# A change to a kernel

A Trainium2 kernel in raw Bass. Each change is traced through the code before it is run; then its result is given, and at the end why.

## The inputs

The reference program's inputs, by name, type and shape:

~~~text
x: float32 [32, 128, 128]
ctx_1024: float32 [32, 128, 128]
g_xattn: float32 [1]
g_ffn: float32 [1]
L0_xattn_W_q: float32 [16, 128, 8]
L0_xattn_W_k: float32 [16, 128, 8]
L0_xattn_W_v: float32 [16, 128, 8]
L0_xattn_W_o: float32 [128, 128]
L0_xattn_b_o: float32 [128]
L0_ffn_W1: float32 [512, 128]
L0_ffn_b1: float32 [512]
L0_ffn_W2: float32 [128, 512]
L0_ffn_b2: float32 [128]
~~~

## The kernel

This version passes the check below.

~~~python
from contextlib import ExitStack
import concourse.bass as bass
from concourse import mybir
P = 128
D = 128
B = 32
H = 16
DK = D // H
FF = 4 * D
FC = FF // P
NPART = 3
PROD = NPART * NPART * DK
MROW = 96
QUAD = 4
UNITS = H // QUAD
PAIRS = H // 2
VW = 2 * DK + 1
BODY = 6
LEAD, LAG = 5, 4
RING = 6
FIRST = LAG + 1
LOOPS = (B - LEAD - 1 - FIRST) // BODY
LAST = FIRST + LOOPS * BODY
GROUP = 4
GROUPS = B // GROUP
CTX = 3
XFIRST, XNEXT = 2, 8
LN_EPS = 1e-5
TWO_ONES = 1 + 0x3F80 / 2 ** 23
ALU = mybir.AluOpType
ACT = mybir.ActivationFunctionType
AX = mybir.AxisListType
F32 = mybir.dt.float32
BF16 = mybir.dt.bfloat16
assert BODY % RING == 0 and BODY % (2 * CTX) == 0 and B % CTX == CTX - 1
def entry(T, m):
    return m if isinstance(T, int) else T * BODY + m
def live(T, m):
    return not isinstance(T, int) or 0 <= m < B
def steps(T, m, per=1, part=None):
    part = per if part is None else part
    if isinstance(T, int):
        return 0 if m < 0 else per * m + part if m < B else per * B
    assert per * m + part > 0
    return T * (BODY * per) + (per * m + part)
def after(eng, sem, T, m, per=1, part=None):
    value = steps(T, m, per, part)
    if not isinstance(value, int) or value > 0:
        eng.wait_ge(sem, value)
def transfers(T, m, ring, per=1):
    if isinstance(T, int):
        return 0 if m < 0 else 16 * per * (m // ring + 1)
    assert m // ring + 1 > 0
    return T * (16 * per * (BODY // ring)) + 16 * per * (m // ring + 1)
def landed(eng, sems, T, m, per=1):
    value = transfers(T, m, len(sems), per)
    if not isinstance(value, int) or value > 0:
        eng.wait_ge(sems[m % len(sems)], value)
def periods(eng, period):
    for n in range(-LEAD - 1, FIRST):
        period(0, n)
    with eng.Fori(0, LOOPS) as T:
        for n in range(FIRST, FIRST + BODY):
            period(T, n)
    for n in range(LAST, B + LAG):
        period(0, n)
def build(nc, x, ctxT, W_attn, W_ffn, gates, biases, out, part_dram):
    with ExitStack() as es:
        def sb(name, shape, dt=F32):
            return es.enter_context(nc.sbuf_tensor(name, shape, dt))
        def ps(name, shape, dt=F32):
            return es.enter_context(nc.psum_tensor(name, shape, dt))
        def sem(name):
            return es.enter_context(nc.semaphore(name))
        xs = sb("xs", [P, B, D])
        ctx_sb = sb("ctx_sb", [D, 2 * CTX, P])
        x2T = sb("x2T", [D, B * P])
        w_attn = sb("w_attn", [D, 4, D])
        wq, wk, wv, wo = (w_attn[:, i] for i in range(4))
        w_ffn = sb("w_ffn", [P, 2 * FF + FC])
        w1, w2, b1_sb = w_ffn[:, 0:FF], w_ffn[:, FF:2 * FF], w_ffn[:, 2 * FF:]
        tern = sb("tern", [P, 2, FF])
        wsum = sb("wsum", [P, 2])
        wscale = sb("wscale", [P, 3, 2])
        gate = sb("gate", [P, 2])
        tgate = sb("tgate", [P, 2])
        brow = sb("brow", [1, 2 * D])
        brest = sb("brest", [1, 2, 2 * D])
        bsplit = sb("bsplit", [1, NPART, 2 * D], BF16)
        bparts = sb("bparts", [NPART, 2 * D], BF16)
        ones3 = sb("ones3", [NPART, P], BF16)
        ones = sb("ones", [P, P])
        ident = sb("ident", [P, P])
        identb = sb("identb", [P, P], BF16)
        mhalf = sb("mhalf", [P, 1])
        st1 = sb("st1", [P, 2, 6])
        mv1 = sb("mv1", [P, 2, 2])
        nv1 = sb("nv1", [P, 2, 2])
        rs1 = sb("rs1", [P, 2])
        xh = sb("xh", [P, 2, D])
        xhT = sb("xhT", [D, 2, P])
        parts = sb("parts", [P, 2, 2, NPART, P], BF16)
        rest = sb("rest", [P, 2, 2, P])
        qa = sb("qa", [P, RING, H, P], BF16)
        ka = sb("ka", [P, RING, H, P], BF16)
        va = sb("va", [P, RING, PAIRS, VW])
        nmax = sb("nmax", [P, 2, H])
        nrest = sb("nrest", [P, 2, 2, H])
        npart = sb("npart", [P, 2, P // H, H], BF16)
        zeros = sb("zeros", [P, 2 * P])
        nT = sb("nT", [NPART * H, 2, P], BF16)
        probs = sb("probs", [P, 2, UNITS, QUAD * P])
        oT = sb("oT", [P, 2, 4 * P])
        rden = sb("rden", [P, 2, H])
        on = sb("on", [P, 2, D])
        onT = sb("onT", [D, 2, P])
        x2 = sb("x2", [P, 2, D])
        st2 = sb("st2", [P, 2, 6])
        mv2 = sb("mv2", [P, 2, 2])
        nv2 = sb("nv2", [P, 2, 2])
        rs2 = sb("rs2", [P, 2])
        xh2 = sb("xh2", [P, 2, D])
        hT = sb("hT", [P, 2, FC, GROUP * P])
        res = sb("res", [P, 2, GROUP, D])
        pS = [ps(f"pS{i}", [P, QUAD * P]) for i in range(2)]
        pT = [ps(f"pT{i}", [P, QUAD * P]) for i in range(2)]
        pO = ps("pO", [P, 4 * P])
        pR = ps("pR", [P, 4 * P])
        pA = ps("pA", [P, 4 * P])
        pB = ps("pB", [P, 4 * P])
        pAb = pA[:, :].bitcast(BF16)
        hbank = [pS[0], pS[1], pT[0], pT[1]]
        ybank = [pO, pR]
        x_in = [sem(f"x_in{i}") for i in range(3)]
        ctx_in = [sem(f"ctx_in{i}") for i in range(2)]
        proj_in, w_in, small_in, bias_in = sem("proj_in"), sem("w_in"), sem("small_in"), sem("bias_in")
        parts_stored = [sem(f"parts_stored{i}") for i in range(3)]
        aug_loaded = [sem(f"aug_loaded{i}") for i in range(RING)]
        max_loaded = [sem(f"max_loaded{i}") for i in range(2)]
        out_stored = [sem(f"out_stored{i}") for i in range(2)]
        ident_zero, ident_made, identb_made, consts_made = (
            sem("ident_zero"), sem("ident_made"), sem("identb_made"), sem("consts_made"))
        q_pad, k_pad = sem("q_pad"), sem("k_pad")
        va_made, pO_made = sem("va_made"), sem("pO_made")
        gates_made, bias_step, bias_split = sem("gates_made"), sem("bias_step"), sem("bias_split")
        wsum_made, wtotal_made, wstep, w_made = sem("wsum_made"), sem("wtotal_made"), sem("wstep"), sem("w_made")
        scored, keyed, pv_done = sem("scored"), sem("keyed"), sem("pv_done")
        o_turned, on_turned, wo_done = sem("o_turned"), sem("on_turned"), sem("wo_done")
        max_turned, xh_turned, projected, xh2_turned = sem("max_turned"), sem("xh_turned"), sem("projected"), sem("xh2_turned")
        reduced, bn1_done, mv1_done, stats1 = sem("reduced"), sem("bn1_done"), sem("mv1_done"), sem("stats1")
        xh_made, rest_made, rden_made, on_made = sem("xh_made"), sem("rest_made"), sem("rden_made"), sem("on_made")
        x2_made, bn2_done, mv2_done, stats2 = sem("x2_made"), sem("bn2_done"), sem("mv2_done"), sem("stats2")
        exped, max_copied, o_copied, on_copied = sem("exped"), sem("max_copied"), sem("o_copied"), sem("on_copied")
        xh_copied, v_copied, first_made, x2_kept, xh2_copied = (
            sem("xh_copied"), sem("v_copied"), sem("first_made"), sem("x2_kept"), sem("xh2_copied"))
        nsplit, max_split, rs1_made, mid_made, parts_made, rs2_made, xh2_made = (
            sem("nsplit"), sem("max_split"), sem("rs1_made"), sem("mid_made"), sem("parts_made"), sem("rs2_made"),
            sem("xh2_made"))
        hidden, gelued, y_done, res_made = sem("hidden"), sem("gelued"), sem("y_done"), sem("res_made")
        x_dram = x.rearrange("b s d -> s b d")
        out_dram = out.rearrange("(g b) s d -> g s b d", b=GROUP)
        block = es.enter_context(nc.Block())
        @block.sync
        def _(sp):
            def load_context(T, m):
                after(sp, projected, T, m - CTX - 1)
                first, group = max(m, 0), (m + 1) // CTX
                slot = (first + 1) % (2 * CTX)
                count = m + CTX - first
                sp.dma_start(ctx_sb[:, slot:slot + count], ctxT[:, bass.ds(entry(T, first), count), :]
                             ).then_inc(ctx_in[group % 2], 16)
            edges = [0, XFIRST, XNEXT, B]
            for i in range(3):
                part = slice(edges[i], edges[i + 1])
                sp.dma_start(xs[:, part, :], x_dram[:, part, :]).then_inc(x_in[i], 16)
                if i < 2:
                    load_context(0, i * CTX - 1)
            def period(T, n):
                m = n + LEAD - 2
                if live(T, m):
                    if isinstance(T, int) and m < RING:
                        sp.wait_ge(q_pad, m + 1)
                        sp.wait_ge(k_pad, m + 1)
                    dslot = m % 3
                    landed(sp, parts_stored, T, m)
                    qsrc = part_dram[dslot, 0].rearrange("i (k h) s -> (i k) (h s)", k=DK)
                    ksrc = part_dram[dslot, 1].rearrange("j (k h) s -> k j (h s)", k=DK)
                    sp.dma_start(qa[0:PROD, m % RING], qsrc.unsqueeze(1).to_broadcast([NPART * DK, NPART, H * P])
                                 ).then_inc(aug_loaded[m % RING], 16)
                    for i in range(NPART):
                        rows = slice(i * NPART * DK, (i + 1) * NPART * DK)
                        sp.dma_start(ka[rows, m % RING], ksrc).then_inc(aug_loaded[m % RING], 16)
                m = n + 1
                if live(T, m):
                    after(sp, max_copied, T, m)
                    sp.dma_start(qa[MROW:MROW + NPART, m % RING], nT[:, m % 2]).then_inc(max_loaded[m % 2], 16)
                m = n + LEAD - 1
                if live(T, m):
                    after(sp, parts_made, T, m)
                    sp.dma_start(part_dram[m % 3].rearrange("w i r s -> r (w i) s"),
                                 parts[:, m % 2].rearrange("p w i s -> p (w i) s")).then_inc(parts_stored[m % 3], 16)
                if live(T, n + LEAD + CTX) and (n + LEAD) % CTX == CTX - 1 and n >= -LEAD:
                    load_context(T, n + LEAD + CTX)
                if isinstance(T, int) and n == -3:
                    sp.wait_ge(bias_split, 1)
                    sp.dma_start(bparts[:, :], bsplit[:, :, :]).then_inc(bias_in, 16)
            periods(sp, period)
            def store(T, g):
                group = g if isinstance(T, int) else T * 2 + g
                sp.wait_ge(res_made, group + 1)
                sp.dma_start(out_dram[group], res[:, g % 2]).then_inc(out_stored[g % 2], 16)
            with sp.Fori(0, GROUPS // 2) as T:
                for g in range(2):
                    store(T, g)
            for g in range(2):
                sp.wait_ge(out_stored[g], 16 * (GROUPS // 2))
        @block.gpsimd
        def _(pool):
            pool.memset(ident[:, :], 0.0).then_inc(ident_zero, 1)
            pool.wait_ge(ident_zero, 1)
            pool.affine_select(out=ident[:, :], in_=ident[:, :], compare_op=ALU.not_equal, fill=1.0, base=0,
                               pattern=[[-1, P]], channel_multiplier=1).then_inc(ident_made, 1)
            pool.memset(zeros[:, :], 0.0).then_inc(consts_made, 1)
            pool.memset(npart[:, :, :, :], 0.0).then_inc(consts_made, 1)
            pool.memset(mhalf[:, :], -0.5).then_inc(consts_made, 1)
            pool.wait_ge(consts_made, 3)
            def period(T, n):
                m = n + LEAD + 1
                if isinstance(T, int) and m < RING:
                    after(pool, rs1_made, T, m - 1)
                    pool.memset(qa[64:P, m].rearrange("p h s -> p (h s)").bitcast(F32), 0.0).then_inc(q_pad, 1)
                    pool.wait_ge(q_pad, m + 1)
                m = n + 1
                if live(T, m):
                    s = m % 2
                    after(pool, reduced, T, m, UNITS)
                    after(pool, max_turned, T, m - 2)
                    pool.tensor_tensor(npart[:, s, 0], nmax[:, s], zeros[:, 0:H], ALU.add).then_inc(nsplit, 1)
                    after(pool, nsplit, T, m, 4, 1)
                    pool.tensor_tensor(nrest[:, s, 0], nmax[:, s], npart[:, s, 0], ALU.subtract).then_inc(nsplit, 1)
                    after(pool, nsplit, T, m, 4, 2)
                    pool.tensor_tensor(npart[:, s, 1], nrest[:, s, 0], zeros[:, 0:H], ALU.add).then_inc(nsplit, 1)
                    after(pool, nsplit, T, m, 4, 3)
                    pool.tensor_tensor(npart[:, s, 2], nrest[:, s, 0], npart[:, s, 1], ALU.subtract
                                       ).then_inc(nsplit, 1)
                m = n + LEAD - 1
                s = m % 2
                if live(T, m):
                    after(pool, rest_made, T, m)
                    landed(pool, parts_stored, T, m - 2)
                    pool.tensor_tensor(parts[:, s, :, 1], rest[:, s], zeros[:, :].rearrange("p (w s) -> p w s", w=2),
                                       ALU.add).then_inc(mid_made, 1)
                k = n - 3
                if live(T, k):
                    after(pool, stats2, T, k)
                    pool.tensor_tensor(rs2[:, k % 2:k % 2 + 1], nv2[:, k % 2, 1:2], mhalf[:, :], ALU.pow
                                       ).then_inc(rs2_made, 1)
                    after(pool, rs2_made, T, k)
                if live(T, m):
                    after(pool, mid_made, T, m)
                    pool.tensor_tensor(parts[:, s, :, 2], rest[:, s], parts[:, s, :, 1], ALU.subtract
                                       ).then_inc(parts_made, 1)
                if live(T, k):
                    pool.tensor_scalar(xh2[:, k % 2], x2[:, k % 2], nv2[:, k % 2, 0:1], rs2[:, k % 2:k % 2 + 1],
                                       ALU.add, ALU.mult).then_inc(xh2_made, 1)
                m = n + LEAD + 1
                if live(T, m):
                    s = m % 2
                    after(pool, stats1, T, m)
                    pool.tensor_tensor(rs1[:, s:s + 1], nv1[:, s, 1:2], mhalf[:, :], ALU.pow).then_inc(rs1_made, 1)
            periods(pool, period)
        @block.scalar
        def _(act):
            act.dma_start(w_attn[:, :, :], W_attn).then_inc(proj_in, 16)
            act.dma_start(gate[:, :], gates.partition_broadcast(P)).then_inc(small_in, 16)
            act.dma_start(brow[:, :], biases).then_inc(small_in, 16)
            act.dma_start(w_ffn[:, :], W_ffn).then_inc(w_in, 16)
            act.wait_ge(small_in, 16 * 2)
            act.activation(tgate[:, :], gate[:, :], ACT.Tanh).then_inc(gates_made, 1)
            act.wait_ge(va_made, 1)
            def exp(T, n, u):
                if not live(T, n):
                    return
                after(act, keyed, T, n, UNITS, u + 1)
                after(act, pv_done, T, n - 2, 2, u // 2 + 1)
                act.activation(probs[:, n % 2, u], pT[u % 2][:, :], ACT.Exp, scale=float(DK) ** -0.5
                               ).then_inc(exped, 1)
            def period(T, n):
                exp(T, n - 1, 2)
                m = n - 2
                if live(T, m):
                    after(act, pv_done, T, m, 2)
                    after(act, o_turned, T, m - 2)
                    act.copy(oT[:, m % 2], pO[:, :]).then_inc(o_copied, 1)
                exp(T, n - 1, 3)
                m = n + 1
                if live(T, m):
                    s = m % 2
                    after(act, max_turned, T, m)
                    landed(act, max_loaded, T, m - 2)
                    act.copy(nT[:, s], pAb[0:NPART * H, 0:P]).then_inc(max_copied, 1)
                exp(T, n, 0)
                m = n - 4
                if live(T, m):
                    after(act, xh2_turned, T, m)
                    e = entry(T, m)
                    act.copy(x2T[:, bass.ds(e * P, P)], pB[:, 0:P]).then_inc(xh2_copied, 1)
                m = n + LEAD
                if live(T, m):
                    after(act, xh_turned, T, m)
                    act.copy(xhT[:, m % 2], pA[:, 0:P]).then_inc(xh_copied, 1)
                m = n - 3
                if live(T, m):
                    after(act, x2_made, T, m)
                    act.copy(xs[:, entry(T, m), :], x2[:, m % 2]).then_inc(x2_kept, 1)
                exp(T, n, 1)
                m = n - 2
                if live(T, m):
                    after(act, on_turned, T, m)
                    act.copy(onT[:, m % 2], pB[:, 0:P]).then_inc(on_copied, 1)
                m = n + LEAD
                if live(T, m):
                    after(act, projected, T, m)
                    stored_before(act, T, m)
                    act.copy(parts[:, m % 2, :, 0], pA[:, 0:2 * P].rearrange("p (w s) -> p w s", w=2)
                             ).then_inc(first_made, 1)
                    after(act, pv_done, T, m - RING, 2)
                    act.copy(va[:, m % RING, :, 0:2 * DK],
                             pA[:, 2 * P:3 * P].rearrange("p (j w) -> p j w", j=PAIRS)).then_inc(v_copied, 1)
            def stored_before(eng, T, m):
                landed(eng, parts_stored, T, m - 2)
            periods(act, period)
            def gelu(T, g):
                group = g if isinstance(T, int) else T * 2 + g
                for c in range(FC):
                    act.wait_ge(hidden, group * FC + (c + 1))
                    if not isinstance(T, int) or g >= 2:
                        act.wait_ge(y_done, group - 1)
                    act.activation(hT[:, g % 2, c], hbank[c][:, :], ACT.Gelu, bias=b1_sb[:, c:c + 1]
                                   ).then_inc(gelued, 1)
            gelu(0, 0)
            gelu(0, 1)
            with act.Fori(1, GROUPS // 2) as T:
                for g in range(2):
                    gelu(T, g)
        @block.vector
        def _(dve):
            dve.memset(ones3[:, :], 1.0).then_inc(identb_made, 1)
            dve.memset(va[:, :, :, :], 1.0).then_inc(va_made, 1)
            dve.wait_ge(ident_made, 1)
            dve.tensor_copy(identb[:, :], ident[:, :]).then_inc(identb_made, 1)
            def split_biases():
                dve.wait_ge(small_in, 16 * 2)
                dve.tensor_copy(bsplit[:, 0], brow[:, :]).then_inc(bias_step, 1)
                dve.wait_ge(bias_step, 1)
                dve.tensor_tensor(brest[:, 0], brow[:, :], bsplit[:, 0], ALU.subtract).then_inc(bias_step, 1)
                dve.wait_ge(bias_step, 2)
                dve.tensor_copy(bsplit[:, 1], brest[:, 0]).then_inc(bias_step, 1)
                dve.wait_ge(bias_step, 3)
                dve.tensor_tensor(bsplit[:, 2], brest[:, 0], bsplit[:, 1], ALU.subtract).then_inc(bias_split, 1)
            def weight_sums():
                dve.wait_ge(w_in, 16)
                dve.memset(ones[:, :], 1.0)
                dve.memset(pO[:, :], 0.0).then_inc(pO_made, 1)
                for i, w in enumerate((w1, w2)):
                    ins = dve.tensor_reduce(wsum[:, i:i + 1], w[:, :], AX.X, ALU.add, apply_absolute_value=True)
                ins.then_inc(wsum_made, 1)
            def ternary():
                dve.wait_ge(wtotal_made, 1)
                dve.tensor_scalar(wscale[:, 0], pR[:, 0:2], 1.0 / (D * FF), 1e-8, ALU.mult, ALU.max).then_inc(wstep, 1)
                dve.wait_ge(wstep, 1)
                dve.tensor_scalar(wscale[:, 1], wscale[:, 0], 0.5, None, ALU.mult).then_inc(wstep, 1)
                dve.tensor_scalar(wscale[:, 2], wscale[:, 0], -0.5, None, ALU.mult).then_inc(wstep, 1)
                dve.wait_ge(wstep, 3)
                for i, w in enumerate((w1, w2)):
                    step = 3 + 3 * i
                    dve.tensor_scalar(tern[:, 0], w[:, :], wscale[:, 1, i:i + 1], None, ALU.is_gt).then_inc(wstep, 1)
                    dve.wait_ge(wstep, step + 1)
                    dve.scalar_tensor_tensor(out=tern[:, 1], in0=w[:, :], scalar=wscale[:, 2, i:i + 1],
                                             in1=tern[:, 0], op0=ALU.is_lt, op1=ALU.subtract).then_inc(wstep, 1)
                    dve.wait_ge(wstep, step + 2)
                    dve.tensor_tensor(tern[:, 0], w[:, :], tern[:, 1], ALU.add).then_inc(wstep, 1)
                    dve.wait_ge(wstep, step + 3)
                    dve.tensor_tensor(w[:, :], w[:, :], tern[:, 0], ALU.subtract).then_inc(w_made, 1)
                    dve.wait_ge(w_made, i + 1)
            def row_max(T, m, u):
                if not live(T, m):
                    return
                after(dve, scored, T, m, UNITS, u + 1)
                if u == 0:
                    after(dve, nsplit, T, m - 2, 4)
                dve.tensor_reduce(nmax[:, m % 2, u * QUAD:(u + 1) * QUAD],
                                  pS[u % 2][:, :].rearrange("p (h s) -> p h s", h=QUAD), AX.X, ALU.max,
                                  negate=True).then_inc(reduced, 1)
            def statistics(T, k, m):
                if live(T, k):
                    dve.bn_aggr(mv2[:, k % 2], st2[:, k % 2]).then_inc(mv2_done, 1)
                if live(T, m):
                    dve.bn_aggr(mv1[:, m % 2], st1[:, m % 2]).then_inc(mv1_done, 1)
                for e, mv, nv, agg, done in ((k, mv2, nv2, mv2_done, stats2), (m, mv1, nv1, mv1_done, stats1)):
                    if live(T, e):
                        after(dve, agg, T, e)
                        dve.tensor_scalar(nv[:, e % 2, 0:1], mv[:, e % 2, 0:1], -1.0, None, ALU.mult)
                        dve.tensor_scalar(nv[:, e % 2, 1:2], mv[:, e % 2, 1:2], LN_EPS, None, ALU.add
                                          ).then_inc(done, 1)
            def period(T, n):
                m = n + LEAD + 1
                if isinstance(T, int) and m < RING:
                    dve.memset(ka[64:P, m].rearrange("p h s -> p (h s)").bitcast(F32), TWO_ONES).then_inc(k_pad, 1)
                row_max(T, n + 2, 0)
                m = n + LEAD - 1
                if live(T, m):
                    s = m % 2
                    after(dve, first_made, T, m)
                    after(dve, v_copied, T, m)
                    after(dve, parts_made, T, m - 2)
                    dve.tensor_tensor(rest[:, s], pA[:, 0:2 * P].rearrange("p (w s) -> p w s", w=2),
                                      parts[:, s, :, 0], ALU.subtract).then_inc(rest_made, 1)
                row_max(T, n + 2, 1)
                m = n + LEAD
                if live(T, m):
                    after(dve, rs1_made, T, m)
                    after(dve, xh_turned, T, m - 2)
                    dve.tensor_scalar(xh[:, m % 2], xs[:, entry(T, m), :], nv1[:, m % 2, 0:1], rs1[:, m % 2:m % 2 + 1],
                                      ALU.add, ALU.mult).then_inc(xh_made, 1)
                m = n - 3
                if live(T, m):
                    s = m % 2
                    if isinstance(T, int) and m == 0:
                        dve.wait_ge(gates_made, 1)
                    after(dve, wo_done, T, m)
                    after(dve, xh2_made, T, m - 2)
                    after(dve, x2_kept, T, m - 2)
                    dve.scalar_tensor_tensor(out=x2[:, s], in0=pB[:, 0:P], scalar=tgate[:, 0:1],
                                             in1=xs[:, entry(T, m), :], op0=ALU.mult, op1=ALU.add).then_inc(x2_made, 1)
                    after(dve, x2_made, T, m)
                    dve.bn_stats(st2[:, s], x2[:, s]).then_inc(bn2_done, 1)
                    after(dve, bn2_done, T, m)
                row_max(T, n + 2, 2)
                m = n - 2
                if live(T, m):
                    s = m % 2
                    after(dve, o_turned, T, m)
                    den = pR[:, :].rearrange("p (b c) -> p b c", b=2)[:, :, 2 * DK:2 * P]
                    den = den.rearrange("p b (r c) -> p b r c", r=2)[:, :, :, 0:97:32]
                    dve.reciprocal(rden[:, s].rearrange("p (b r j) -> p b r j", b=2, r=2), den).then_inc(rden_made, 1)
                    after(dve, rden_made, T, m)
                    dve.tensor_tensor(on[:, s].rearrange("p (h k) -> p h k", h=H),
                                      pR[:, :].rearrange("p (h c) -> p h c", h=H)[:, :, 0:DK],
                                      rden[:, s].unsqueeze(2).to_broadcast([P, H, DK]), ALU.mult
                                      ).then_inc(on_made, 1)
                m = n + LEAD + 1
                if live(T, m):
                    if isinstance(T, int) and m in (0, XFIRST, XNEXT):
                        dve.wait_ge(x_in[(0, XFIRST, XNEXT).index(m)], 16)
                    dve.bn_stats(st1[:, m % 2], xs[:, entry(T, m), :]).then_inc(bn1_done, 1)
                    after(dve, bn1_done, T, m)
                row_max(T, n + 2, 3)
                statistics(T, n - 3, n + LEAD + 1)
                if isinstance(T, int) and n == -4:
                    split_biases()
                    weight_sums()
                if isinstance(T, int) and n == -3:
                    ternary()
            periods(dve, period)
            def residual(T, g):
                group = g if isinstance(T, int) else T * 2 + g
                dve.wait_ge(y_done, group + 1)
                if not isinstance(T, int):
                    dve.wait_ge(out_stored[g], T * 16)
                dve.scalar_tensor_tensor(out=res[:, g], in0=ybank[g][:, :].rearrange("p (b d) -> p b d", b=GROUP),
                                         scalar=tgate[:, 1:2], in1=xs[:, bass.ds(group * GROUP, GROUP), :],
                                         op0=ALU.mult, op1=ALU.add).then_inc(res_made, 1)
            dve.wait_ge(x2_kept, B)
            residual(0, 0)
            residual(0, 1)
            with dve.Fori(1, GROUPS // 2) as T:
                for g in range(2):
                    residual(T, g)
        @block.tensor
        def _(pe):
            pe.wait_ge(ident_made, 1)
            pe.wait_ge(identb_made, 2)
            pe.wait_ge(proj_in, 16)
            def scores(T, n, u):
                if not live(T, n):
                    return
                if u == 0:
                    landed(pe, aug_loaded, T, n, 1 + NPART)
                after(pe, reduced, T, n if u >= 2 else n - 1, UNITS, (u - 2) % UNITS + 1)
                for j in range(QUAD):
                    h = u * QUAD + j
                    mm = pe.matmul(pS[u % 2][:, j * P:(j + 1) * P], qa[0:MROW, n % RING, h], ka[0:MROW, n % RING, h],
                                   start=True, stop=True)
                mm.then_inc(scored, 1)
            def keyed_scores(T, n, u):
                if not live(T, n):
                    return
                if u == 0:
                    landed(pe, max_loaded, T, n)
                after(pe, exped, T, n if u >= 2 else n - 1, UNITS, (u - 2) % UNITS + 1)
                for j in range(QUAD):
                    h = u * QUAD + j
                    mm = pe.matmul(pT[u % 2][:, j * P:(j + 1) * P], ka[:, n % RING, h], qa[:, n % RING, h],
                                   start=True, stop=True)
                mm.then_inc(keyed, 1)
            def probs_v(T, n, b):
                if not live(T, n):
                    return
                after(pe, exped, T, n, UNITS, 2 * b + 2)
                if b == 0:
                    if isinstance(T, int) and n == 0:
                        pe.wait_ge(pO_made, 1)
                    after(pe, v_copied, T, n)
                    after(pe, o_copied, T, n - 1)
                for j in range(4):
                    pr = probs[:, n % 2, 2 * b:2 * b + 2, j * P:(j + 1) * P]
                    mm = pe.matmul(pO[32 * j:32 * j + VW, b * 2 * P:(b + 1) * 2 * P].rearrange("p (r s) -> p r s", r=2),
                                   va[:, n % RING, 4 * b + j], pr, start=True, stop=True)
                mm.then_inc(pv_done, 1)
            def turn_o(T, n):
                if not live(T, n):
                    return
                after(pe, o_copied, T, n)
                after(pe, on_made, T, n - 1)
                for b in range(2):
                    for r in range(2):
                        at = b * 2 * P + r * (P - DK)
                        mm = pe.transpose(pR[:, at:at + P], oT[:, n % 2, (2 * b + r) * P:(2 * b + r + 1) * P], ident[:, :])
                mm.then_inc(o_turned, 1)
            def turn_on(T, n):
                if not live(T, n):
                    return
                after(pe, on_made, T, n)
                after(pe, xh2_copied, T, n - 2)
                pe.transpose(pB[:, 0:P], on[:, n % 2], ident[:, :]).then_inc(on_turned, 1)
            def project_out(T, n):
                if not live(T, n):
                    return
                after(pe, on_copied, T, n)
                if isinstance(T, int) and n == 0:
                    pe.wait_ge(bias_in, 16)
                pe.matmul(pB[:, 0:P], onT[:, n % 2], wo[:, :], start=True, stop=False)
                pe.matmul(pB[:, 0:P], ones3[:, :], bparts[:, 0:D], start=False, stop=True).then_inc(wo_done, 1)
            def turn_xh2(T, n):
                if not live(T, n):
                    return
                after(pe, xh2_made, T, n)
                after(pe, x2_made, T, n + 1)
                after(pe, xh2_copied, T, n - 1)
                pe.transpose(pB[:, 0:P], xh2[:, n % 2], ident[:, :]).then_inc(xh2_turned, 1)
            def turn_max(T, n):
                if not live(T, n):
                    return
                after(pe, nsplit, T, n, 4)
                after(pe, rest_made, T, n + 3)
                after(pe, max_copied, T, n - 1)
                pe.transpose(pAb[:, 0:P], npart[:, n % 2].rearrange("p i h -> p (i h)"), identb[:, :]
                             ).then_inc(max_turned, 1)
            def turn_xh(T, n):
                if not live(T, n):
                    return
                after(pe, xh_made, T, n)
                after(pe, rest_made, T, n - 1)
                after(pe, max_copied, T, n - 4)
                pe.transpose(pA[:, 0:P], xh[:, n % 2], ident[:, :]).then_inc(xh_turned, 1)
            def project(T, n):
                if not live(T, n):
                    return
                after(pe, xh_copied, T, n)
                if n == 0 or n % CTX == CTX - 1:
                    landed_group = (n + 1) // CTX
                    pe.wait_ge(ctx_in[landed_group % 2], T * 16 * (BODY // (2 * CTX)) + 16 * (landed_group // 2 + 1))
                ctx_n = ctx_sb[:, (n + 1) % (2 * CTX)]
                pe.matmul(pA[:, 0:P], wq[:, :], xhT[:, n % 2], start=True, stop=True)
                pe.matmul(pA[:, P:2 * P], wk[:, :], ctx_n, start=True, stop=True)
                pe.matmul(pA[:, 2 * P:3 * P], ctx_n, wv[:, :], start=True, stop=True).then_inc(projected, 1)
            def period(T, n):
                scores(T, n + 2, 0)
                keyed_scores(T, n - 1, 2)
                project_out(T, n - 3)
                scores(T, n + 2, 1)
                keyed_scores(T, n - 1, 3)
                probs_v(T, n - 1, 0)
                turn_o(T, n - 2)
                turn_max(T, n + 1)
                scores(T, n + 2, 2)
                keyed_scores(T, n, 0)
                turn_xh2(T, n - 4)
                turn_xh(T, n + LEAD)
                scores(T, n + 2, 3)
                keyed_scores(T, n, 1)
                turn_on(T, n - 2)
                probs_v(T, n - 1, 1)
                project(T, n + LEAD)
                if isinstance(T, int) and n == -4:
                    pe.wait_ge(wsum_made, 1)
                    pe.matmul(pR[:, 0:2], ones[:, :], wsum[:, :], start=True, stop=True).then_inc(wtotal_made, 1)
            periods(pe, period)
            def up(T, g):
                group = g if isinstance(T, int) else T * 2 + g
                if isinstance(T, int) and g == 0:
                    pe.wait_ge(w_made, 2)
                    pe.wait_ge(reduced, B * UNITS)
                    pe.wait_ge(exped, B * UNITS)
                    pe.wait_ge(xh2_copied, B)
                    pe.wait_ge(on_made, B)
                for c in range(FC):
                    if not isinstance(T, int) or g >= 1:
                        pe.wait_ge(gelued, (group - 1) * FC + (c + 1))
                    pe.matmul(hbank[c][:, :], w1[:, c * P:(c + 1) * P], x2T[:, bass.ds(group * GROUP * P, GROUP * P)],
                              start=True, stop=True).then_inc(hidden, 1)
            def down(T, g):
                group = g if isinstance(T, int) else T * 2 + g
                pe.wait_ge(gelued, (group + 1) * FC)
                if not isinstance(T, int) or g >= 2:
                    pe.wait_ge(res_made, group - 1)
                for b in range(GROUP):
                    to = ybank[g % 2][:, b * D:(b + 1) * D]
                    for c in range(FC):
                        pe.matmul(to, hT[:, g % 2, c, b * P:(b + 1) * P], w2[:, c * D:(c + 1) * D],
                                  start=(c == 0), stop=False)
                    mm = pe.matmul(to, ones3[:, :], bparts[:, D:2 * D], start=False, stop=True)
                mm.then_inc(y_done, 1)
            up(0, 0)
            up(0, 1)
            down(0, 0)
            up(0, 2)
            down(0, 1)
            with pe.Fori(1, GROUPS // 2 - 1) as T:
                up(T, 1)
                down(T, 0)
                up(T, 2)
                down(T, 1)
            up(0, GROUPS - 1)
            down(0, GROUPS - 2)
            down(0, GROUPS - 1)
def kernel(**inputs):
    import numpy as np
    import concourse.bacc as bacc
    from concourse.bass_utils import run_bass_kernel_spmd
    a = {k: np.asarray(v) for k, v in inputs.items()}
    W_attn = [a["L0_xattn_W_" + w].transpose(1, 2, 0).reshape(D, D) for w in "qk"]
    W_attn.append(a["L0_xattn_W_v"].reshape(2, 2, 4, D, DK).transpose(3, 0, 2, 1, 4).reshape(D, D))
    W_attn.append(a["L0_xattn_W_o"].T)
    laid = {
        "x": a["x"],
        "ctxT": a["ctx_1024"].transpose(2, 0, 1),
        "W_attn": np.stack(W_attn, 1),
        "W_ffn": np.concatenate([
            a["L0_ffn_W1"].T,
            a["L0_ffn_W2"].T.reshape(FC, P, D).transpose(1, 0, 2).reshape(P, FF),
            a["L0_ffn_b1"].reshape(FC, P).T], 1),
        "gates": np.concatenate([a["g_xattn"], a["g_ffn"]]),
        "biases": np.concatenate([a["L0_xattn_b_o"], a["L0_ffn_b2"]]).reshape(1, 2 * D),
    }
    nc = bacc.Bacc("TRN2", target_bir_lowering=False, num_devices=1)
    arrays, aps = {}, []
    for name, v in laid.items():
        arrays[name] = np.ascontiguousarray(v)
        aps.append(nc.dram_tensor(name, arrays[name].shape, F32, kind="ExternalInput").ap())
    out = nc.dram_tensor("out", (B, P, D), F32, kind="ExternalOutput").ap()
    part_dram = nc.dram_tensor("part_dram", (3, 2, NPART, P, P), BF16, kind="Internal").ap()
    build(nc, *aps, out, part_dram)
    r = run_bass_kernel_spmd(nc, [arrays], core_ids=[0])
    return r.results[0]["out"]
~~~

## The check

Each version is built for the chip and then run in the instruction-level simulator with its race detector on. The run must end, and the outputs must be finite and agree with the reference within bounds. A version can fail by a data race, a semaphore race, a deadlock, NaN or inf, wrong values, a read of memory that it has not written, or a refusal by the build. The simulator fills memory that was never written with NaN and refuses most reads of bytes that still belong to an earlier tile.

## Change 1, to the kernel above

~~~diff
--- before.py
+++ after.py
@@ -16,7 +16,7 @@
 PAIRS = H // 2
 VW = 2 * DK + 1
 BODY = 6
-LEAD, LAG = 5, 4
+LEAD, LAG = 6, 4
 RING = 6
 FIRST = LAG + 1
 LOOPS = (B - LEAD - 1 - FIRST) // BODY
@@ -128,7 +128,7 @@
         pR = ps("pR", [P, 4 * P])
         pA = ps("pA", [P, 4 * P])
         pB = ps("pB", [P, 4 * P])
-        pAb = pA[:, :].bitcast(BF16)
+        pRb = pR[:, :].bitcast(BF16)
         hbank = [pS[0], pS[1], pT[0], pT[1]]
         ybank = [pO, pR]
         x_in = [sem(f"x_in{i}") for i in range(3)]
@@ -146,7 +146,7 @@
         wsum_made, wtotal_made, wstep, w_made = sem("wsum_made"), sem("wtotal_made"), sem("wstep"), sem("w_made")
         scored, keyed, pv_done = sem("scored"), sem("keyed"), sem("pv_done")
         o_turned, on_turned, wo_done = sem("o_turned"), sem("on_turned"), sem("wo_done")
-        max_turned, xh_turned, projected, xh2_turned = sem("max_turned"), sem("xh_turned"), sem("projected"), sem("xh2_turned")
+        max_turned, xh_turned, projected, v_projected, xh2_turned = sem("max_turned"), sem("xh_turned"), sem("projected"), sem("v_projected"), sem("xh2_turned")
         reduced, bn1_done, mv1_done, stats1 = sem("reduced"), sem("bn1_done"), sem("mv1_done"), sem("stats1")
         xh_made, rest_made, rden_made, on_made = sem("xh_made"), sem("rest_made"), sem("rden_made"), sem("on_made")
         x2_made, bn2_done, mv2_done, stats2 = sem("x2_made"), sem("bn2_done"), sem("mv2_done"), sem("stats2")
@@ -163,7 +163,7 @@
         @block.sync
         def _(sp):
             def load_context(T, m):
-                after(sp, projected, T, m - CTX - 1)
+                after(sp, v_projected, T, m - CTX - 1)
                 first, group = max(m, 0), (m + 1) // CTX
                 slot = (first + 1) % (2 * CTX)
                 count = m + CTX - first
@@ -176,6 +176,10 @@
                 if i < 2:
                     load_context(0, i * CTX - 1)
             def period(T, n):
+                m = n + 1
+                if live(T, m):
+                    after(sp, max_copied, T, m)
+                    sp.dma_start(qa[MROW:MROW + NPART, m % RING], nT[:, m % 2]).then_inc(max_loaded[m % 2], 16)
                 m = n + LEAD - 2
                 if live(T, m):
                     if isinstance(T, int) and m < RING:
@@ -190,10 +194,6 @@
                     for i in range(NPART):
                         rows = slice(i * NPART * DK, (i + 1) * NPART * DK)
                         sp.dma_start(ka[rows, m % RING], ksrc).then_inc(aug_loaded[m % RING], 16)
-                m = n + 1
-                if live(T, m):
-                    after(sp, max_copied, T, m)
-                    sp.dma_start(qa[MROW:MROW + NPART, m % RING], nT[:, m % 2]).then_inc(max_loaded[m % 2], 16)
                 m = n + LEAD - 1
                 if live(T, m):
                     after(sp, parts_made, T, m)
@@ -227,9 +227,21 @@
             def period(T, n):
                 m = n + LEAD + 1
                 if isinstance(T, int) and m < RING:
-                    after(pool, rs1_made, T, m - 1)
+                    after(pool, parts_made, T, n + LEAD - 2)
+                    after(pool, rs1_made, T, n + LEAD - 1)
                     pool.memset(qa[64:P, m].rearrange("p h s -> p (h s)").bitcast(F32), 0.0).then_inc(q_pad, 1)
                     pool.wait_ge(q_pad, m + 1)
+                m = n + LEAD
+                if live(T, m):
+                    s = m % 2
+                    after(pool, stats1, T, m)
+                    after(pool, xh_made, T, m - 2)
+                    pool.tensor_tensor(rs1[:, s:s + 1], nv1[:, s, 1:2], mhalf[:, :], ALU.pow).then_inc(rs1_made, 1)
+                k = n - LAG
+                if live(T, k):
+                    after(pool, stats2, T, k)
+                    pool.tensor_tensor(rs2[:, k % 2:k % 2 + 1], nv2[:, k % 2, 1:2], mhalf[:, :], ALU.pow
+                                       ).then_inc(rs2_made, 1)
                 m = n + 1
                 if live(T, m):
                     s = m % 2
@@ -243,6 +255,8 @@
                     after(pool, nsplit, T, m, 4, 3)
                     pool.tensor_tensor(npart[:, s, 2], nrest[:, s, 0], npart[:, s, 1], ALU.subtract
                                        ).then_inc(nsplit, 1)
+                if live(T, k):
+                    after(pool, rs2_made, T, k)
                 m = n + LEAD - 1
                 s = m % 2
                 if live(T, m):
@@ -250,24 +264,13 @@
                     landed(pool, parts_stored, T, m - 2)
                     pool.tensor_tensor(parts[:, s, :, 1], rest[:, s], zeros[:, :].rearrange("p (w s) -> p w s", w=2),
                                        ALU.add).then_inc(mid_made, 1)
-                k = n - 3
                 if live(T, k):
-                    after(pool, stats2, T, k)
-                    pool.tensor_tensor(rs2[:, k % 2:k % 2 + 1], nv2[:, k % 2, 1:2], mhalf[:, :], ALU.pow
-                                       ).then_inc(rs2_made, 1)
-                    after(pool, rs2_made, T, k)
+                    pool.tensor_scalar(xh2[:, k % 2], x2[:, k % 2], nv2[:, k % 2, 0:1], rs2[:, k % 2:k % 2 + 1],
+                                       ALU.add, ALU.mult).then_inc(xh2_made, 1)
                 if live(T, m):
                     after(pool, mid_made, T, m)
                     pool.tensor_tensor(parts[:, s, :, 2], rest[:, s], parts[:, s, :, 1], ALU.subtract
                                        ).then_inc(parts_made, 1)
-                if live(T, k):
-                    pool.tensor_scalar(xh2[:, k % 2], x2[:, k % 2], nv2[:, k % 2, 0:1], rs2[:, k % 2:k % 2 + 1],
-                                       ALU.add, ALU.mult).then_inc(xh2_made, 1)
-                m = n + LEAD + 1
-                if live(T, m):
-                    s = m % 2
-                    after(pool, stats1, T, m)
-                    pool.tensor_tensor(rs1[:, s:s + 1], nv1[:, s, 1:2], mhalf[:, :], ALU.pow).then_inc(rs1_made, 1)
             periods(pool, period)
         @block.scalar
         def _(act):
@@ -293,22 +296,16 @@
                     after(act, o_turned, T, m - 2)
                     act.copy(oT[:, m % 2], pO[:, :]).then_inc(o_copied, 1)
                 exp(T, n - 1, 3)
-                m = n + 1
-                if live(T, m):
-                    s = m % 2
-                    after(act, max_turned, T, m)
-                    landed(act, max_loaded, T, m - 2)
-                    act.copy(nT[:, s], pAb[0:NPART * H, 0:P]).then_inc(max_copied, 1)
                 exp(T, n, 0)
+                m = n + LEAD
+                if live(T, m):
+                    after(act, xh_turned, T, m)
+                    act.copy(xhT[:, m % 2], pA[:, 0:P]).then_inc(xh_copied, 1)
                 m = n - 4
                 if live(T, m):
                     after(act, xh2_turned, T, m)
                     e = entry(T, m)
                     act.copy(x2T[:, bass.ds(e * P, P)], pB[:, 0:P]).then_inc(xh2_copied, 1)
-                m = n + LEAD
-                if live(T, m):
-                    after(act, xh_turned, T, m)
-                    act.copy(xhT[:, m % 2], pA[:, 0:P]).then_inc(xh_copied, 1)
                 m = n - 3
                 if live(T, m):
                     after(act, x2_made, T, m)
@@ -318,12 +315,23 @@
                 if live(T, m):
                     after(act, on_turned, T, m)
                     act.copy(onT[:, m % 2], pB[:, 0:P]).then_inc(on_copied, 1)
+                m = n + 1
+                if live(T, m):
+                    s = m % 2
+                    after(act, max_turned, T, m)
+                    landed(act, max_loaded, T, m - 2)
+                    act.copy(nT[:, s], pRb[0:NPART * H, 0:P]).then_inc(max_copied, 1)
                 m = n + LEAD
-                if live(T, m):
-                    after(act, projected, T, m)
+                if live(T, m - 1):
+                    after(act, v_projected, T, m - 1)
+                if live(T, m):
+                    if m == 0:
+                        after(act, projected, T, m)
                     stored_before(act, T, m)
                     act.copy(parts[:, m % 2, :, 0], pA[:, 0:2 * P].rearrange("p (w s) -> p w s", w=2)
                              ).then_inc(first_made, 1)
+                m = n + LEAD - 1
+                if live(T, m):
                     after(act, pv_done, T, m - RING, 2)
                     act.copy(va[:, m % RING, :, 0:2 * DK],
                              pA[:, 2 * P:3 * P].rearrange("p (j w) -> p j w", j=PAIRS)).then_inc(v_copied, 1)
@@ -412,7 +420,7 @@
                 if live(T, m):
                     s = m % 2
                     after(dve, first_made, T, m)
-                    after(dve, v_copied, T, m)
+                    after(dve, v_copied, T, m - 1)
                     after(dve, parts_made, T, m - 2)
                     dve.tensor_tensor(rest[:, s], pA[:, 0:2 * P].rearrange("p (w s) -> p w s", w=2),
                                       parts[:, s, :, 0], ALU.subtract).then_inc(rest_made, 1)
@@ -523,6 +531,7 @@
                     return
                 after(pe, o_copied, T, n)
                 after(pe, on_made, T, n - 1)
+                after(pe, max_copied, T, n + 2)
                 for b in range(2):
                     for r in range(2):
                         at = b * 2 * P + r * (P - DK)
@@ -553,28 +562,30 @@
                 if not live(T, n):
                     return
                 after(pe, nsplit, T, n, 4)
-                after(pe, rest_made, T, n + 3)
-                after(pe, max_copied, T, n - 1)
-                pe.transpose(pAb[:, 0:P], npart[:, n % 2].rearrange("p i h -> p (i h)"), identb[:, :]
+                after(pe, on_made, T, n - 3)
+                pe.transpose(pRb[:, 0:P], npart[:, n % 2].rearrange("p i h -> p (i h)"), identb[:, :]
                              ).then_inc(max_turned, 1)
             def turn_xh(T, n):
                 if not live(T, n):
                     return
                 after(pe, xh_made, T, n)
                 after(pe, rest_made, T, n - 1)
-                after(pe, max_copied, T, n - 4)
+                after(pe, v_copied, T, n - 2)
                 pe.transpose(pA[:, 0:P], xh[:, n % 2], ident[:, :]).then_inc(xh_turned, 1)
             def project(T, n):
-                if not live(T, n):
-                    return
-                after(pe, xh_copied, T, n)
-                if n == 0 or n % CTX == CTX - 1:
-                    landed_group = (n + 1) // CTX
-                    pe.wait_ge(ctx_in[landed_group % 2], T * 16 * (BODY // (2 * CTX)) + 16 * (landed_group // 2 + 1))
-                ctx_n = ctx_sb[:, (n + 1) % (2 * CTX)]
-                pe.matmul(pA[:, 0:P], wq[:, :], xhT[:, n % 2], start=True, stop=True)
-                pe.matmul(pA[:, P:2 * P], wk[:, :], ctx_n, start=True, stop=True)
-                pe.matmul(pA[:, 2 * P:3 * P], ctx_n, wv[:, :], start=True, stop=True).then_inc(projected, 1)
+                if live(T, n):
+                    after(pe, xh_copied, T, n)
+                    if n == 0 or n % CTX == CTX - 1:
+                        group = (n + 1) // CTX
+                        pe.wait_ge(ctx_in[group % 2], T * 16 * (BODY // (2 * CTX)) + 16 * (group // 2 + 1))
+                    pe.matmul(pA[:, 0:P], wq[:, :], xhT[:, n % 2], start=True, stop=True)
+                    pe.matmul(pA[:, P:2 * P], wk[:, :], ctx_sb[:, (n + 1) % (2 * CTX)], start=True, stop=True
+                              ).then_inc(projected, 1)
+                if live(T, n - 1):
+                    if not live(T, n):
+                        pe.wait_ge(rest_made, B)
+                    pe.matmul(pA[:, 2 * P:3 * P], ctx_sb[:, n % (2 * CTX)], wv[:, :], start=True, stop=True
+                              ).then_inc(v_projected, 1)
             def period(T, n):
                 scores(T, n + 2, 0)
                 keyed_scores(T, n - 1, 2)
@@ -583,14 +594,14 @@
                 keyed_scores(T, n - 1, 3)
                 probs_v(T, n - 1, 0)
                 turn_o(T, n - 2)
-                turn_max(T, n + 1)
                 scores(T, n + 2, 2)
                 keyed_scores(T, n, 0)
+                turn_xh(T, n + LEAD)
                 turn_xh2(T, n - 4)
-                turn_xh(T, n + LEAD)
                 scores(T, n + 2, 3)
                 keyed_scores(T, n, 1)
                 turn_on(T, n - 2)
+                turn_max(T, n + 1)
                 probs_v(T, n - 1, 1)
                 project(T, n + LEAD)
                 if isinstance(T, int) and n == -4:
~~~

### Trace

1. Hunks in order.
- `LEAD` 5→6 shifts every `n + LEAD` index; `LOOPS = 20//6 = 3`, `LAST = 23`.
- `pAb` becomes `pRb`: the max transpose moves to bank `pR`.
- New semaphore `v_projected`; `load_context` waits on it.
- SP: the `nT`→`qa[96:99]` load moves to the head of the period.
- Pool: new pad waits; `rs1(n+6)` and `rs2(n-4)` move to the head; `xh2` uses `k = n-4`.
- ACT: `xhT` copy earlier, `nT` copy later, `va` copy lags one entry.
- DVE: `rest` waits `v_copied(m-1)`.
- PE: new waits in `turn_o`, `turn_max`, `turn_xh`; V lags one entry; period reordered.

2. Ranges. The prologue runs n = -7..4, the loop covers 5..22, the tail 23..35. Apart from the context loads, the largest loop index is `n + LEAD + 1` = 29. The smallest wait index is `xh2_made(n-5)` = 0, giving 1 > 0 for the assert. Pool `k = n-4` reaches 31 at n = 35.

3. Context. Loads fire at `(n+6) % 3 == 2`: m = 5, 8, 11, then 14, 17 plus 6T, ending at 29..31; n = 23 gives m = 32, not live. V(e) reads slot `(e+1) % 6`, the slot K(e) read. Load m = 5 overwrites slots 0..2 (entries 0, 1) after `v_projected(1)`, the last read of entry 1. Entry 11 waits `ctx_in[0] >= 48` (groups 0, 2, 4); entry 29 waits 96, six loads. Counts agree.

4. Bank `pR`, period n. Can two engines meet in it? `turn_o(n-2)` writes, DVE reads and raises `on_made(n-2)`. `turn_max(n+1)` waits `on_made(n+1-3)`, the same entry. ACT reads `pRb` after `max_turned(n+1)`. `turn_o(n-1)` waits `max_copied(n+1)`; for entries 30 and 31 `steps` caps at 32, which is reached. `turn_o` rewrites columns 0..127, covering the 64 words the bf16 transpose used. The prologue use `pR[:, 0:2]` is read in `ternary` at DVE period -3, followed by `wait_ge(wstep, 1)`. `turn_max(0)` waits `nsplit(0)`, which waits `reduced(0)` from DVE period -2. The final `down` into `pR` follows `gelued`, raised by ACT after its last `nT` copy. The bank passes hand to hand.

5. Bank `pA`. `turn_xh(n+6)` waits `rest_made(n+5)` and `v_copied(n+4)`, the last readers. `project(n+6)` waits `xh_copied(n+6)` and writes Q, K, then V(n+5). ACT waits `v_projected(n+5)` before copying Q and K of n+6. The Trainium skill, "TensorE: Matmul & The Clock Gate", states that matmuls start and end in program order, so that increment covers Q and K. At m = 0 no V exists and `after(act, projected, T, m)` stands in; loop values of m are 11..16, never 0. DVE `rest(n+6)` waits `first_made(n+6)` and `v_copied(n+5)`, both ACT reads. At n = 26 V(31) alone is written, after `rest_made >= 32`, and `rest(31)` had waited `first_made(31)` and `v_copied(30)`. No overlap remains.

6. Ring `qa`/`ka`. SP period n loads entry n+4 over entry n-2, last read by `keyed_scores(n-2, 3)` in PE period n-1. With `LEAD` = 6, is that read finished? SP now first waits `max_copied(n+1)`, which waits `max_turned(n+1)` from PE period n, later on the same engine. The first reuse is n = 2 (entry 6 over 0), the last n = 27; n+1 is live throughout. Pads: `q_pad` and `k_pad` for m = 0..5 come at n = -7..-2, and SP still waits on them.

7. `part_dram`, three slots. The store of n+5 overwrites entry n+2, which the aug loads read. PE confirms those loads only at `scores(n+2, 0)` in period n. At n = -2 (entry 3 over 0) the `max_copied(-1)` wait is absent, so is the store unguarded? It waits `parts_made(3)`, behind `rest_made(3)`. In DVE's period `row_max(T, n + 2, 0)` precedes `rest`, and it waits `scored(0)`, raised after `landed(pe, aug_loaded, ...)`. That chain holds for every n.

8. Ring `va`. The copy of n+5 waits `pv_done(n-1)` in full, raised by `probs_v(n-1, 1)`, which PE issues before `project`. Closed.

9. Pool buffers. `rs1(m)` waits `stats1(m)` and `xh_made(m-2)`, its previous reader. DVE rewrites `nv1[(n+7)%2]` after waiting `rs1_made(n+6)`. `rs2(k)` waits `stats2(k)`, and DVE's `x2(k)` waited `xh2_made(k-2)`, so Pool's old reads of `rs2`, `nv2` and `x2` are done. The `xh2(k)` write replaces what `turn_xh2(k-2)` read in PE period n-2; `stats2(k)` follows `wo_done(k)` from PE period n-1, in the tail too. `after(pool, rs2_made, T, k)` precedes the read of `rs2`. The pad waits `parts_made(n+4)` and `rs1_made(n+5)` name Pool's own work of period n-1.

10. Cycles inside period n.
- `turn_xh(n+6)` needs DVE `xh`, which needs Pool `rs1(n+6)`, which needs only `stats1` of DVE period n-1.
- `turn_xh2(n-4)` needs Pool `xh2(n-4)`, behind `reduced(n+1)` (period n-1), `max_turned(n-1)` (n-2), `rest_made(n+5)` (DVE, right after `scored(n+2, 0)`) and `parts_stored(n+3)` (SP n-2).
- ACT order `xhT`, `x2T`, `exp(n,1)`, `onT`, `nT`, `parts` matches PE order `turn_xh`, `turn_xh2`, `keyed(n,1)`, `turn_on`, `turn_max`, `project`.
- ACT's `stored_before` needs store n+4 from SP period n-1, which needs `max_copied(n)` and `parts_made(n+4)`, both period n-1.
- `keyed_scores(n, 0)` needs `max_loaded(n)` from SP period n-1.
- SP's `v_projected(n+5)` wait ends with PE period n, and that context is needed at n+3.

Every edge points backward.

11. DMA semaphores. The max load n+1 shares `max_loaded` with n-1; ACT's `landed(max_loaded, m-2)` precedes the copy that releases it, and PE waited in period n-1. The store n+6 reuses the `parts_stored` slot of n+3 after SP and Pool have waited on it. `projected` is waited once, for 1, and its second increment follows `xh_copied(1)`, later on ACT than that wait. No wait can be met by the wrong increment.

12. Legality. `pRb` is the same bitcast of a same-shaped bank; Pool touches only SBUF; one semaphore is added and no memory.

13. Forecast. No fault was found in order, counts or indices. The riskiest accesses are the ring reload of entry n+4, closed by `after(sp, max_copied, T, m)` now heading SP's period, and the `part_dram` store at n = -2, closed by `row_max(T, n + 2, 0)` preceding `rest`. The version should pass.

Verdict before the run: it passes the check (chance of passing: 88 in 100).

### Result

The version passed the check.

## Why change 1 passed

A near version failed with a data race:

~~~text
PsumBankConflict: PSUM bank conflict (core 0): Activation READ(pA) and the earlier PE WRITE(pA) both use PSUM bank 6, partitions 0-31, and nothing orders them: the earlier instruction is PE instruction #7 and engine Activation is only synchronized with PE instructions through #6.
Prior Instruction I-2783 :  PE Matmult out=[dt.float32@pA_set+256:[[512, 128], [1, 128]]] in=[dt.float32@w_attn_set+256:[[512, 128], [1, 128]], dt.float32@ctx_sb_set+128:[[768, 128], [1, 128]]] start_tensor_calc=True stop_tensor_calc=True tile_size=(128, 128) tile_position=(0, 0)  update:S[v_projected]++1
[cut]
~~~

From that version to this one:

~~~diff
--- before.py
+++ after.py
@@ -323,6 +323,9 @@
                     act.copy(nT[:, s], pRb[0:NPART * H, 0:P]).then_inc(max_copied, 1)
                 m = n + LEAD
-                if live(T, m):
-                    after(act, projected, T, m)
+                if live(T, m - 1):
+                    after(act, v_projected, T, m - 1)
+                if live(T, m):
+                    if m == 0:
+                        after(act, projected, T, m)
                     stored_before(act, T, m)
                     act.copy(parts[:, m % 2, :, 0], pA[:, 0:2 * P].rearrange("p (w s) -> p w s", w=2)
@@ -330,5 +333,4 @@
                 m = n + LEAD - 1
                 if live(T, m):
-                    after(act, v_projected, T, m)
                     after(act, pv_done, T, m - RING, 2)
                     act.copy(va[:, m % RING, :, 0:2 * DK],
~~~

The change splits `project` so that Q and K of entry n and V of entry n-1 go into the one bank `pA`, V last. For n = 0 there is no V, so the PE sequence is `turn_xh(0)`, Q(0), K(0), `turn_xh(1)`, Q(1), K(1), V(0): counted from 1, K(1) is the sixth and V(0) the seventh. `projected` now rises on the K matmul, so a reader released by it can meet the V matmul still writing columns 256..383.

For the matmuls, the near version's `parts` copy waited only `after(act, projected, T, m)`. The message shows that gap: Activation reads `pA` against I-2783, the matmul at `pA_set+256` that raises `v_projected`, and is synchronized only through PE instruction #6, one short of #7. Its `ctx_sb_set+128` is slot 1, which fits V(0); #6 is then K(1), which raises `projected`, so the reader is the `parts` copy of entry 1.

The columns differ, yet the rule is per bank: the Trainium skill, "PSUM — Partial Sum Buffer", states that two engines on one bank and quadrant collide even at different addresses, which agrees with the message.

`after(act, v_projected, T, m - 1)` ahead of the copy closes it, and it covers Q and K because matmuls end in program order. It also guards the `va` copy that follows. At m = 0 `projected` suffices, since `project` issues no V for n = 0, and the next write to `pA`, `turn_xh(1)`, waits `rest_made(0)`. The original was safe because V itself raised `projected`. On a chip: not run.

The trace in hindsight. Step 5 decided it: it placed ACT's `v_projected(n+5)` wait before the Q and K copy, handled m = 0, and closed the lone V(31) with `rest_made >= 32`. One statement in step 10 is false: `rs1(n+6)` does not need only `stats1`, it also waits `xh_made(n+4)` from DVE period n-2, an edge that still points backward. Step 5 used the wait to show that Q and K were complete, without stating the bank rule that makes it necessary against the V write. Step 13 named the ring reload and the `part_dram` store as the riskiest accesses, not the `pA` read where the near version broke. The result settles, for the simulator, that the chains of steps 6, 7 and 10 hold.

To carry over. When a change moves a semaphore increment off the last matmul of a group that shares a PSUM bank, check that each other-engine reader of that bank and quadrant waits on the last write issued to it, or that the later writes wait for that reader, even where the columns are disjoint.
